# A change to a kernel

A Trainium2 kernel in Tile for eight cores. Each change is traced through the code before it is run; then its result is given, and at the end why.

## The inputs

From the reference program:

~~~python
kernel_name = 'mk_seq_preln_d1_jaxref_r8_4b14d4'
_drawn_inputs = setup_float32
def setup_float32(seed: int=0):
    np.random.seed(seed)
    _w = jnp.asarray
    def _L0_attn_setup():
        import jax, jax.numpy as jnp
        import numpy as np
        HEADS = 16
        def _fm(t):
            return jax.nn.elu(t) + 1.0
        key = jax.random.key(0)
        ks = jax.random.split(key, 9)
        B, N, D = (4, 1024, 128)
        s = 1.0 / np.sqrt(D)
        return {'x': jax.random.normal(ks[0], (B, N, D), dtype=jnp.float32), 'wq': jax.random.normal(ks[1], (D, D), dtype=jnp.float32) * s, 'bq': jnp.zeros((D,), dtype=jnp.float32), 'wk': jax.random.normal(ks[2], (D, D), dtype=jnp.float32) * s, 'bk': jnp.zeros((D,), dtype=jnp.float32), 'wv': jax.random.normal(ks[3], (D, D), dtype=jnp.float32) * s, 'bv': jnp.zeros((D,), dtype=jnp.float32), 'wo': jax.random.normal(ks[4], (D, D), dtype=jnp.float32) * s, 'bo': jnp.zeros((D,), dtype=jnp.float32)}
    _L0_attn_in = _L0_attn_setup()
    def _L0_ffn_setup():
        import jax, jax.numpy as jnp
        import numpy as np
        B, S, D, E, F = (2, 256, 128, 8, 512)
        key = jax.random.key(0)
        ks = jax.random.split(key, 4)
        return {'hidden_states': jax.random.normal(ks[0], (B, S, D), dtype=jnp.float32), 'Wr': jax.random.normal(ks[1], (D, E), dtype=jnp.float32) * (1.0 / np.sqrt(D)), 'W1': jax.random.normal(ks[2], (E, D, F), dtype=jnp.float32) * (1.0 / np.sqrt(D)), 'b1': jnp.zeros((E, F), dtype=jnp.float32), 'W2': jax.random.normal(ks[3], (E, F, D), dtype=jnp.float32) * (1.0 / np.sqrt(F)), 'b2': jnp.zeros((E, D), dtype=jnp.float32)}
    _L0_ffn_in = _L0_ffn_setup()
    _d = {'L0_attn_x': _L0_attn_in['x'], 'L0_attn_wq': _L0_attn_in['wq'], 'L0_attn_bq': _L0_attn_in['bq'], 'L0_attn_wk': _L0_attn_in['wk'], 'L0_attn_bk': _L0_attn_in['bk'], 'L0_attn_wv': _L0_attn_in['wv'], 'L0_attn_bv': _L0_attn_in['bv'], 'L0_attn_wo': _L0_attn_in['wo'], 'L0_attn_bo': _L0_attn_in['bo'], 'L0_ffn_Wr': _L0_ffn_in['Wr'], 'L0_ffn_W1': _L0_ffn_in['W1'], 'L0_ffn_b1': _L0_ffn_in['b1'], 'L0_ffn_W2': _L0_ffn_in['W2'], 'L0_ffn_b2': _L0_ffn_in['b2']}
    _x0 = _d['L0_attn_x']
    _d['L0_attn_x'] = jax.random.normal(jax.random.fold_in(jax.random.key(0), 1), (4, 512, 128), dtype=_x0.dtype)
    del _x0
    return _d
def setup_float32(seed=0):
    import zlib
    import numpy as np
    out = dict(_drawn_inputs(seed))
    spreads = {'L0_attn_bq': (0.0, 2.0),
     'L0_attn_bk': (0.0, 2.0),
     'L0_attn_bv': (0.0, 0.1),
     'L0_attn_bo': (0.0, 0.1),
     'L0_ffn_b1': (0.0, 0.314),
     'L0_ffn_b2': (0.0, 0.1)}
    factors = {}
    for name, (base, spread) in spreads.items():
        noise = np.random.default_rng([zlib.crc32(name.encode()), seed]).standard_normal(out[name].shape)
        drawn = base * np.exp(spread * noise) if base else spread * noise
        out[name] = jnp.asarray(drawn.astype(out[name].dtype))
    for name, factor in factors.items():
        out[name] = (out[name] * factor).astype(out[name].dtype)
    return out
def setup_inputs():
    return {k: jnp.asarray(v).astype(jnp.bfloat16) for k, v in setup_float32(0).items()}
~~~

## The kernel

This version passes the check below.

~~~python
from concourse import bass, libnrt, mybir
F32 = mybir.dt.float32
BF = mybir.dt.bfloat16
U32 = mybir.dt.uint32
I32 = mybir.dt.int32
ACT = mybir.ActivationFunctionType
ALU = mybir.AluOpType
AX = mybir.AxisListType
ENG = mybir.EngineType
CAP = 64
EPS_HI = 134 * 2.0**-27
CAP8_BITS = 0x44000000
def input_shard_spec():
    return {"L0_attn_x": (("core_a", "core_b"), None, None)}
def kernel(tc, ins, outs):
    nc = tc.nc
    out = outs[0]
    W = {k.replace("L0_attn_", "").replace("L0_ffn_", ""): v[tuple(slice(None) for _ in v.shape)] for k, v in ins.items()}
    V, S, T, G, Y = nc.vector, nc.scalar, nc.tensor, nc.gpsimd, nc.sync
    with tc.sbuf_pool(name="sb", bufs=1) as sb, tc.psum_pool(name="ps", bufs=1) as ps:
        def st(shape, dt=BF, name=None):
            return sb.tile(shape, dt, name=name, tag=name)
        def bank(b, shape, name, dt=F32):
            return ps.tile(shape, dt, name=name, tag=f"b{b}")
        with tc.manual_schedule(engines={ENG.PE, ENG.Activation, ENG.DVE, ENG.Pool, ENG.SP}):
            body(tc, nc, W, V, S, T, G, Y, st, bank, out)
def body(tc, nc, W, V, S, T, G, Y, st, bank, out):
    xa = st([128, 4, 128], name="xa")
    wkvq = st([128, 384], name="wkvq")
    wr = st([128, 8], name="wr")
    wo = st([128, 128], name="wo")
    bo = st([128, 1], name="bo")
    w1 = st([128, 8, 512], name="w1")
    w2 = st([128, 8, 512], name="w2")
    bkq = st([128, 256], name="bkq")
    b1 = st([128, 512], name="b1")
    b2 = st([128, 128], name="b2")
    row = st([128, 2, 8], name="row")
    vb1 = st([128, 256], name="vb1")
    Y.dma_start(out=xa[:], in_=W["x"][0].rearrange("(p j) d -> p j d", j=4))
    S.dma_start(out=wkvq[:, 0:128], in_=W["wk"])
    ones = st([128, 128], name="ones")
    eights = st([128, 128], name="eights")
    V.memset(ones[:], 1.0)
    V.memset(bkq[:], 0.0)
    V.memset(bkq[0:2, :], 1.0)
    V.memset(b1[:], 0.0)
    V.memset(b2[:], 0.0)
    ones4 = ones[:].unsqueeze(1).broadcast_to([128, 4, 128])
    Y.dma_start(out=bkq[0:1, 0:128], in_=W["bk"].unsqueeze(0))
    S.dma_start(out=wkvq[:, 256:384], in_=W["wq"])
    S.preload_act_table_set("natural_log_exp_and_others")
    Y.dma_start(out=bkq[0:1, 128:256], in_=W["bq"].unsqueeze(0))
    Y.dma_start(out=wo[:], in_=W["wo"])
    Y.dma_start(out=wr[:], in_=W["Wr"])
    Y.dma_start(out=wkvq[:, 128:256], in_=W["wv"])
    Y.dma_start(out=b1[0:8, :], in_=W["b1"])
    Y.dma_start(out=b2[0:8, :], in_=W["b2"])
    Y.dma_start(out=w1[:], in_=W["W1"].rearrange("e d f -> d e f"))
    Y.dma_start(out=w2[:], in_=W["W2"].rearrange("e (p c) d -> p e (c d)", c=4))
    epsc = st([128, 1], F32, name="epsc")
    neg1 = st([128, 1], F32, name="neg1")
    V.memset(epsc[:], 1e-5)
    V.memset(neg1[:], -1.0)
    CW = st([128, 272], name="CW")
    C, ident = CW[:, 0:128], CW[:, 128:256]
    G.affine_select(ident, ones[:], [[-1, 128]], ALU.is_equal, 0.0, base=0, channel_multiplier=1)
    G.dma_start(out=vb1[:, 0:128], in_=W["bv"].unsqueeze(0).broadcast_to([128, 128]))
    G.dma_start(out=bo[:], in_=W["bo"].unsqueeze(1))
    hpl = G.partition_id() % 2
    G.memset(vb1[:, 128:256], 1.0)
    bm = st([128, 128], name="bm")
    bmt = st([128, 128], name="bmt")
    G.affine_select(bmt[:].rearrange("p (a b) -> p a b", b=8), ones[:].rearrange("p (a b) -> p a b", b=8),
                    [[-8, 16], [0, 8]], ALU.is_ge, 0.0, base=0, channel_multiplier=1)
    G.affine_select(bm[:].rearrange("p (a b) -> p a b", b=8), bmt[:].rearrange("p (a b) -> p a b", b=8),
                    [[8, 16], [0, 8]], ALU.is_ge, 0.0, base=7, channel_multiplier=-1)
    every = [st([128, 8, 128], name=f"every{t}") for t in range(2)]
    V.tensor_scalar(C, ident, 1.0 / 128, None, ALU.subtract)
    V.memset(eights[:], 8.0)
    epsr = st([128, 128], name="epsr")
    V.memset(epsr[:], 0.0)
    V.memset(epsr[0:2, :], 1e-6 - EPS_HI)
    V.memset(epsr[0:1, :], EPS_HI)
    def spin(b, n, k=4):
        warm = bank(b, [128, 512], f"warm{nc.next_id()}")
        for _ in range(n):
            T.matmul(warm[:, 0:128 * k], ones[:], ones4[:, 0:k, :], start=True, stop=True)
    pT = [bank((1, 5)[g], [128, 2, 128], f"pT{g}", BF) for g in range(2)]
    pcwk = bank(0, [128, 128], "pcwk")
    pbk = bank(2, [128, 128], "pbk")
    pcwv = bank(6, [128, 256], "pcwv")
    wc = st([128, 384], name="wc")
    bk1 = st([128, 128], F32, name="bk1")
    stt = st([128, 4, 6], F32, name="stt")
    mv = st([128, 4, 2], F32, name="mv")
    lnv = st([128, 4], F32, name="lnv")
    rs = st([128, 4], F32, name="rs")
    rso = st([128, 2], name="rso")
    xT = st([128, 4, 128], name="xT")
    xs = st([128, 4, 128], name="xs")
    xoT = st([128, 2, 128], name="xoT")
    u1 = st([128, 4, 128], F32, name="u1")
    ek = st([128, 4, 128], name="ek")
    kf = st([128, 4, 128], name="kf")
    spin(7, 4, 4)
    spin(7, 1, 2)
    for j in range(2):
        T.transpose(pT[0][:, j, :], xa[:, j, :], ident)
    T.matmul(pcwk[:], C, wkvq[:, 0:128], start=True, stop=True)
    for j in range(2):
        T.transpose(pT[1][:, j, :], xa[:, 2 + j, :], ident)
    T.matmul(pbk[:], ones[:], bkq[:, 0:128], start=True, stop=True)
    spin(7, 1, 2)
    for j in range(4):
        V.bn_stats(stt[:, j, :], xa[:, j, :])
    for j in range(4):
        V.bn_aggr(mv[:, j, :], stt[:, j, :])
    V.tensor_copy(xT[:, 2:4, :], pT[1][:])
    S.copy(xT[:, 0:2, :], pT[0][:])
    S.copy(wc[:, 0:128], pcwk[:])
    S.copy(bk1[:], pbk[:])
    S.activation(lnv[:], mv[:, :, 1], ACT.Ln, bias=epsc[:], scale=1.0)
    S.activation(rs[:], lnv[:], ACT.Exp, scale=-0.5)
    pkk = [bank((3, 4)[g], [128, 2, 128], f"pkk{g}") for g in range(2)]
    for i in range(2):
        T.matmul(pkk[0][:, i, :], xT[:, i, :], wc[:, 0:128], start=True, stop=True)
    for i in range(2):
        T.matmul(pkk[1][:, i, :], xT[:, 2 + i, :], wc[:, 0:128], start=True, stop=True)
    T.matmul(pcwv[:, 128:256], C, wkvq[:, 256:384], start=True, stop=True)
    spin(7, 1, 4)
    G.tensor_copy(xoT[:], xT[:, bass.ds(hpl, 2, step=2), :])
    G.tensor_copy(rso[:], rs[:, bass.ds(hpl, 2, step=2)])
    def k_in(j):
        V.scalar_tensor_tensor(u1[:, j, :], pkk[j // 2][:, j % 2, :], rs[:, j:j + 1], bk1[:], ALU.mult, ALU.add)
    def k_exp(g):
        S.activation(ek[:, 2 * g:2 * g + 2, :], u1[:, 2 * g:2 * g + 2, :], ACT.Exp, bias=neg1[:], scale=1.0)
    def k_out(E, g):
        sl = slice(2 * g, 2 * g + 2)
        E.scalar_tensor_tensor(kf[:, sl, :], ek[:, sl, :], 1.0, u1[:, sl, :], ALU.min, ALU.max)
    def x_norm(j):
        G.tensor_scalar(xs[:, j, :], xa[:, j, :], rs[:, j:j + 1], None, ALU.mult)
    for j in range(4):
        k_in(j)
    for j in range(2, 4):
        x_norm(j)
    for j in range(2):
        S.activation(xs[:, j, :], xa[:, j, :], ACT.Copy, scale=rs[:, j:j + 1])
    k_exp(0)
    S.copy(wc[:, 256:384], pcwv[:, 128:256])
    k_exp(1)
    prs = bank(1, [128, 2, 128], "prs")
    pwT = bank(0, [128, 128], "pwT", BF)
    woT = st([128, 128], name="woT")
    pset = bank(2, [128, 8], "pset")
    xnT = st([128, 2, 128], name="xnT")
    pq = bank(5, [128, 2, 128], "pq")
    eq_ = st([128, 2, 128], name="eq_")
    qT = st([128, 2, 128], name="qT")
    WO = st([128, 264], name="WO")
    for t in range(2):
        T.matmul(prs[:, t, :], rso[:, t:t + 1].broadcast_to([128, 128]), ident, start=True, stop=True)
    T.matmul(pq[:], bkq[:, 128:256], ones4[:, 0:2, :], start=True, stop=False)
    T.matmul(pset[:], C, wr[:], start=True, stop=True)
    T.transpose(pwT[:], wo[:], ident)
    V.tensor_tensor(xnT[:], xoT[:], prs[:], ALU.mult)
    spin(7, 1, 4)
    T.matmul(pq[:], wc[:, 256:384], xnT[:], start=False, stop=True)
    T.matmul(pcwv[:, 0:128], C, wkvq[:, 128:256], start=True, stop=True)
    spin(7, 1, 1)
    k_out(V, 0)
    S.activation(eq_[:], pq[:], ACT.Exp, bias=neg1[:], scale=1.0)
    k_out(V, 1)
    V.tensor_copy(CW[:, 256:264], pset[:])
    V.tensor_tensor(CW[:, 264:272], pset[:], CW[:, 256:264], ALU.subtract)
    S.copy(woT[:], pwT[:])
    S.copy(wc[:, 128:256], pcwv[:, 0:128])
    V.scalar_tensor_tensor(qT[:], eq_[:], 1.0, pq[:], ALU.min, ALU.max)
    G.tensor_copy(WO[:, 128:256], wo[:])
    G.memset(row[:], 0.0)
    G.iota(row[0:1], [[0, 2], [1, 8]], base=-256, channel_multiplier=0, allow_small_or_imprecise_dtypes=True)
    io8 = st([128, 2, 8], U32, name="io8")
    G.iota(io8[:], [[0, 2], [1, 8]], base=0, channel_multiplier=0)
    up = st([128, 128], name="up")
    G.affine_select(up[:], eights[:], [[1, 128]], ALU.is_gt, 0.0, base=0, channel_multiplier=-1)
    ohs = st([128, 8, CAP], name="ohs")
    G.affine_select(ohs[:], ones[:, 0:CAP].unsqueeze(1).broadcast_to([128, 8, CAP]), [[1, 8], [0, CAP]], ALU.is_equal, 0.0,
                    base=0, channel_multiplier=-1)
    iosl = st([128, 8, CAP], name="iosl")
    G.iota(iosl[:], [[1, 8], [8, CAP]], base=-256, channel_multiplier=0, allow_small_or_imprecise_dtypes=True)
    iocol = st([128, 4], F32, name="iocol")
    G.iota(iocol[0:CAP, :], [[2, 4]], base=-256, channel_multiplier=8, allow_small_or_imprecise_dtypes=True)
    G.iota(iocol[CAP:128, :], [[2, 4]], base=-255, channel_multiplier=8, allow_small_or_imprecise_dtypes=True)
    pM = bank(7, [128, 128], "pM")
    pk0 = bank(4, [128, 128], "pk0")
    pk1 = bank(3, [128, 128], "pk1")
    MT = st([128, 128], name="MT")
    BD = st([128, 2, 128], name="BD")
    pset2 = bank(2, [128, 136], "pset2")
    for j in range(2):
        T.matmul(pM[:], xs[:, j, :], kf[:, j, :], start=(j == 0), stop=False)
    for i in range(2):
        T.matmul(pk1[:], kf[:, i, :], vb1[:, 128:256], start=(i == 0), stop=False)
    for i in range(2):
        T.matmul(pk0[:], kf[:, i, :], vb1[:, 0:128], start=(i == 0), stop=False)
    for j in range(2, 4):
        T.matmul(pM[:], xs[:, j, :], kf[:, j, :], start=False, stop=(j == 3))
    for i in range(2, 4):
        T.matmul(pk1[:], kf[:, i, :], vb1[:, 128:256], start=False, stop=(i == 3))
    for i in range(2, 4):
        T.matmul(pk0[:], kf[:, i, :], vb1[:, 0:128], start=False, stop=False)
    T.matmul(pset2[:, 0:128], woT[:], CW[:, 0:128], start=True, stop=True)
    T.matmul(pset2[:, 128:136], woT[:], CW[:, 256:264], start=True, stop=False)
    T.matmul(pset2[:, 128:136], woT[:], CW[:, 264:272], start=False, stop=True)
    pden = bank(5, [128, 2, 128], "pden")
    T.matmul(pden[:], epsr[:], ones4[:, 0:2, :], start=True, stop=False, skip_group_check=True)
    S.copy(MT[:], pM[:])
    S.copy(WO[:, 0:128], pset2[:, 0:128])
    S.copy(WO[:, 256:264], pset2[:, 128:136])
    V.tensor_tensor(BD[:, 1, :], pk1[:], bm[:], ALU.mult)
    T.matmul(pk0[:], MT[:], wc[:, 128:256], start=False, stop=True)
    V.tensor_tensor(BD[:, 0, :], pk0[:], bm[:], ALU.mult)
    p2 = [bank((0, 3)[t], [128, 256], f"p2{t}") for t in range(2)]
    plv = bank(6, [128, 8], "plv")
    plc = bank(7, [128, 8 + 16], "plc")
    pl = [plv[:, 0:8], plc[:, 0:8]]
    pcm = plc[:, 8:24]
    lz = st([128, 2, 128], F32, name="lz")
    zz = st([128, 2, 128], F32, name="zz")
    sc = st([128, 2, 128], name="sc")
    bob = bo[:].broadcast_to([128, 128])
    pnum = bank(1, [128, 2, 128], "pnum")
    for t in range(2):
        T.matmul(pden[:, t, :], BD[:, 1, :], qT[:, t, :], start=False, stop=True, skip_group_check=True)
    for t in range(2):
        T.matmul(pnum[:, t, :], BD[:, 0, :], qT[:, t, :], start=True, stop=True)
    for t in range(2):
        S.activation(lz[:, t, :], pden[:, t, :], ACT.Ln)
    for t in range(2):
        S.activation(zz[:, t, :], lz[:, t, :], ACT.Exp, scale=-1.0)
    for t in range(2):
        T.matmul(p2[t][:], xoT[:, t, :], CW[:, 0:256], start=True, stop=False, skip_group_check=True)
    for t in range(2):
        T.matmul(pl[t], xoT[:, t, :], CW[:, 256:264], start=True, stop=False, skip_group_check=True)
        T.matmul(pl[t], xoT[:, t, :], CW[:, 264:272], start=False, stop=False, skip_group_check=True)
    for t in range(2):
        T.matmul(p2[t][:], bob, CW[:, 0:256], start=False, stop=False, skip_group_check=True)
        T.matmul(pl[t], bob, CW[:, 256:264], start=False, stop=False, skip_group_check=True)
        T.matmul(pl[t], bob, CW[:, 264:272], start=False, stop=False, skip_group_check=True)
    T.matmul(pcm[:, 0:16], ones[:], row[:].rearrange("p a b -> p (a b)"), start=False, stop=False, skip_group_check=True)
    for t in range(2):
        V.tensor_tensor(sc[:, t, :], pnum[:, t, :], zz[:, t, :], ALU.mult)
    for t in range(2):
        T.matmul(pl[t], sc[:, t, :], WO[:, 256:264], start=False, stop=True, skip_group_check=True)
        T.matmul(p2[t][:], sc[:, t, :], WO[:, 0:256], start=False, stop=True, skip_group_check=True)
    sq = st([128, 2, 128], name="sq")
    ssq = st([128, 2], F32, name="ssq")
    ln2 = st([128, 2], F32, name="ln2")
    cm = st([128, 1], F32, name="cm")
    rn2 = st([128, 2], F32, name="rn2")
    hr = st([128, 2], F32, name="hr")
    l8 = st([128, 2, 8], F32, name="l8")
    ix = st([128, 2, 8], U32, name="ix")
    eqn = st([128, 2, 8], name="eqn")
    dl = st([128, 2, 8], F32, name="dl")
    vj = st([128, 2, 8], F32, name="vj")
    v = st([128, 2], F32, name="v")
    vb = st([128, 2], name="vb")
    xn2 = st([128, 2, 128], name="xn2")
    x2s = st([128, 2, 128], F32, name="x2s")
    P = [st([128, 2, 4, CAP], name=f"P{q}") for q in range(2)]
    PT = st([128, 4, 2, 128], name="PT")
    def hidden_bias(i, dst):
        for k in range(2):
            c = 2 * (i % 2) + k
            T.matmul(dst[:, k], b1[:, c::4], ohs[:, 4 * (i // 2):4 * (i // 2) + 4, :], start=(k == 0), stop=False, skip_group_check=True)
    pre = []
    def hidden_bank(b):
        pre.append(bank(b, [128, 2, 4, CAP], f"pre{b}"))
        hidden_bias(len(pre) - 1, pre[-1])
    hidden_bank(4)
    hidden_bank(2)
    for t in range(2):
        S.activation(sq[:, t, :], p2[t][:, 0:128], ACT.Square, accum_out=ssq[:, t:t + 1])
    for t in range(2):
        V.max(l8[:, t, :], pl[t])
    for t in range(2):
        V.max_index(ix[:, t, :], l8[:, t, :], pl[t])
    V.tensor_tensor(eqn[:], io8[:], ix[:, :, 0:1].broadcast_to([128, 2, 8]), ALU.is_equal)
    V.tensor_tensor(dl[:], l8[:], l8[:, :, 0:1].broadcast_to([128, 2, 8]), ALU.subtract)
    T.matmul(pcm[:, 0:8], up[:], eqn[:, 0, :], start=False, stop=True, skip_group_check=True)
    T.matmul(pcm[:, 8:16], up[:], eqn[:, 1, :], start=False, stop=False, skip_group_check=True)
    T.matmul(pcm[:, 8:16], eights[:], eqn[:, 0, :], start=False, stop=True, skip_group_check=True)
    ptot = bank(1, [128, 8], "ptot")
    for t in range(2):
        T.matmul(ptot[:], eights[:], eqn[:, t, :], start=(t == 0), stop=(t == 1))
    S.activation(ln2[:], ssq[:], ACT.Ln, bias=epsc[:], scale=1.0 / 128)
    S.activation(rn2[:], ln2[:], ACT.Exp, scale=-0.5)
    for t in range(2):
        S.activation(xn2[:, t, :], p2[t][:, 0:128], ACT.Copy, scale=rn2[:, t:t + 1])
    for t in range(2):
        V.scalar_tensor_tensor(vj[:, t, :], pcm[:, 8 * t:8 * t + 8], 1.0, eqn[:, t, :], ALU.mult, ALU.mult, accum_out=v[:, t:t + 1])
    S.preload_act_table_set("gelu_and_others")
    def dispatch(codes):
        for q in range(2):
            for t in range(2):
                V.tensor_scalar(P[q][:, t], iosl[:, 4 * q:4 * q + 4, :], codes[:, t:t + 1], None, ALU.is_equal)
    V.tensor_reduce(cm[:], ptot[:], AX.X, ALU.max)
    dispatch(v)
    G.tensor_copy(vb[:], v[:])
    def hidden(i, dst, src):
        for k in range(2):
            c = 2 * (i % 2) + k
            for j in range(4):
                e = 4 * (i // 2) + j
                T.matmul(dst[:, k, j, :], w1[:, e, c::4], src[:, e, :], start=False, stop=True, skip_group_check=True)
    def slot_bias(dst, g0, firsts):
        for k in range(len(dst)):
            g = g0 + k
            T.matmul(dst[k], ohs[:, 2 * g:2 * g + 2, :].rearrange("p a b -> p (a b)"), b2[:],
                     start=(k in firsts), stop=False, skip_group_check=True)
    def project(q, dst, src, c, js=range(4)):
        for j in js:
            e = 4 * q + j
            T.matmul(dst[e // 2][CAP * (e % 2):CAP * (e % 2) + CAP, :], src[:, c, j, :], w2[:, e, 128 * c:128 * c + 128],
                     start=False, stop=(c == 3), skip_group_check=True)
    hidden_bank(6)
    hidden_bank(7)
    pg = [bank((5, 1)[q], [128, 4, CAP], f"pg{q}") for q in range(2)]
    xe = st([128, 8, CAP], name="xe")
    for q in range(2):
        for t in range(2):
            T.matmul(pg[q][:], xn2[:, t, :], P[q][:, t], start=(t == 0), stop=(t == 1))
    ALLE = (ENG.PE, ENG.Activation, ENG.DVE, ENG.Pool, ENG.SP)
    regs = nc.alloc_registers("over", engines=ALLE)
    reg = {r.engine: r for r in regs}
    def load_most(e):
        nc.reg_load(reg[e], cm[0:1, 0:1].bitcast(I32))
    load_most(ENG.Pool)
    load_most(ENG.SP)
    V.tensor_copy(xe[:, 0:4, :], pg[0][:])
    V.tensor_copy(xe[:, 4:8, :], pg[1][:])
    V.tensor_scalar(hr[:], rn2[:], 0.5, None, ALU.mult)
    V.tensor_tensor(dl[:], dl[:], hr[:].unsqueeze(2).broadcast_to([128, 2, 8]), ALU.mult)
    th = st([128, 2, 8], F32, name="th")
    es = st([128, 2], F32, name="es")
    ta = st([128, 2, 8], F32, name="ta")
    tb = st([128, 2, 8], F32, name="tb")
    pmx = st([128, 2], F32, name="pmx")
    vr = st([128, 2, 128], name="vr")
    for t in range(2):
        G.memset(every[t][:], 0.0)
    h = [st([128, 4, 4, CAP], name=f"h{q}") for q in range(2)]
    osb = st([128, 4, 128], name="osb")
    pvr = bank(5, [128, 2, 128], "pvr")
    poA = bank(1, [128, 2, 128], "poA")
    for i in range(4):
        hidden(i, pre[i], xe)
        if i == 0:
            for t in range(2):
                T.matmul(pvr[:, t, :], vb[:, t:t + 1].broadcast_to([128, 128]), ident, start=True, stop=True)
            V.tensor_copy(vr[:], pvr[:])
        if i == 1:
            S.activation(th[:], dl[:], ACT.Tanh)
        if i == 2:
            load_most(ENG.Activation)
        if i < 3:
            S.activation(h[i // 2][:, 2 * (i % 2):2 * (i % 2) + 2], pre[i][:], ACT.Gelu)
    for m in range(2):
        S.activation(h[1][:, 2:4, 2 * m:2 * m + 2], pre[3][:, :, 2 * m:2 * m + 2], ACT.Gelu)
    poB = [bank((5, 4)[g], [128, 128], f"poB{g}") for g in range(2)]
    po = [poA[:, 0, :], poA[:, 1, :], poB[0][:], poB[1][:]]
    slot_bias(po[0:2], 0, (0,))
    slot_bias(po[2:4], 2, (0, 1))
    load_most(ENG.PE)
    for c in range(4):
        project(0, po, h[0], c)
    def match(g, dst, codes):
        V.tensor_scalar(dst[:, g], codes[:], iocol[:, g:g + 1], None, ALU.is_equal)
    V.tensor_scalar(ta[:], th[:], -1.0, 1.0, ALU.mult, ALU.add)
    match(0, PT, vr)
    V.reciprocal(ta[:], ta[:])
    match(1, PT, vr)
    load_most(ENG.DVE)
    V.scalar_tensor_tensor(tb[:], th[:], 1.0, ta[:], ALU.add, ALU.mult)
    V.tensor_reduce(es[:], tb[:], AX.X, ALU.add)
    match(2, PT, vr)
    V.reciprocal(pmx[:], es[:])
    match(3, PT, vr)
    V.tensor_copy(osb[:, 0:2, :], poA[:])
    y = st([128, 2, 128], name="y")
    yp = [bank((2, 7)[t], [128, 128], f"yp{t}") for t in range(2)]
    def combine(g):
        for t in range(2):
            T.matmul(yp[t][:], PT[:, g, t, :], osb[:, g, :], start=(g == 0), stop=(g == 3))
    for c in range(2):
        project(1, po, h[1], c)
    for m in range(2):
        for c in (2, 3):
            project(1, po, h[1], c, (2 * m, 2 * m + 1))
    V.tensor_copy(osb[:, 2, :], po[2])
    for t in range(2):
        S.copy(x2s[:, t, :], p2[t][:, 128:256])
    S.copy(osb[:, 3, :], po[3])
    combine(0)
    combine(1)
    combine(2)
    combine(3)
    vq = st([128, 2], F32, name="vq")
    vlo = st([128, 2], F32, name="vlo")
    vqb = st([128, 2], name="vqb")
    left = st([1, 1], I32, name="left")
    def more():
        V.tensor_scalar(vq[:], vq[:], -8.0 * CAP, None, ALU.add)
        V.tensor_scalar(vlo[:], vq[:], -256.0, -2048.0, ALU.is_lt, ALU.mult)
        V.tensor_tensor(vqb[:], vq[:], vlo[:], ALU.add)
        dispatch(vq)
        xe2 = st([128, 8, CAP], name="xe2")
        pg2 = bank(0, [128, 8, CAP], "pg2")
        for q in range(2):
            for t in range(2):
                T.matmul(pg2[:, 4 * q:4 * q + 4, :], xn2[:, t, :], P[q][:, t], start=(t == 0), stop=(t == 1))
        V.tensor_copy(xe2[:], pg2[:])
        h2 = [st([128, 4, 4, CAP], name=f"h2{q}") for q in range(2)]
        for i in range(4):
            pr = bank((3, 6)[i % 2], [128, 2, 4, CAP], f"pr{i}")
            hidden_bias(i, pr)
            hidden(i, pr, xe2)
            S.activation(h2[i // 2][:, 2 * (i % 2):2 * (i % 2) + 2], pr[:], ACT.Gelu)
        PT2 = st([128, 4, 2, 128], name="PT2")
        vr2 = st([128, 2, 128], name="vr2")
        pv2 = bank(0, [128, 2, 128], "pv2")
        for t in range(2):
            T.matmul(pv2[:, t, :], vqb[:, t:t + 1].broadcast_to([128, 128]), ident, start=True, stop=True)
        V.tensor_copy(vr2[:], pv2[:])
        for g in range(4):
            match(g, PT2, vr2)
        po2 = bank(3, [128, 4, 128], "po2")
        pos = [po2[:, g, :] for g in range(4)]
        slot_bias(pos, 0, (0,))
        for q in range(2):
            for c in range(4):
                project(q, pos, h2[q], c)
        osb2 = st([128, 4, 128], name="osb2")
        V.tensor_copy(osb2[:], po2[:])
        yp2 = bank(0, [128, 2, 128], "yp2")
        for t in range(2):
            for g in range(4):
                T.matmul(yp2[:, t, :], PT2[:, g, t, :], osb2[:, g, :], start=(g == 0), stop=(g == 3))
        for t in range(2):
            V.scalar_tensor_tensor(x2s[:, t, :], yp2[:, t, :], pmx[:, t:t + 1], x2s[:, t, :], ALU.mult, ALU.add)
    fv = nc.snap(regs, min_val=0, max_val=2**31 - 1)
    with tc.If(fv > CAP8_BITS):
        V.tensor_copy(left[:], cm[0:1, :])
        V.tensor_copy(vq[:], v[:])
        lv = nc.values_load(left[0:1, 0:1], min_val=1, max_val=8 * 256)
        with tc.For_i(1, (lv + (8 * CAP - 1)) // (8 * CAP), 1):
            more()
    for t in range(2):
        V.scalar_tensor_tensor(y[:, t, :], yp[t][:], pmx[:, t:t + 1], x2s[:, t, :], ALU.mult, ALU.add)
    with tc.collective(replica_groups=[list(range(8))], shared_outs=[every[0][:], every[1][:]], sems=2) as cc:
        for arm in tc.SwitchCoreId([ENG.Pool]):
            r = arm.logical % 8
            root = libnrt.PhysicalAddress.from_phys(
                libnrt.logical_to_physical_core_id(arm.logical - r, arm.node_id_4), node_id=arm.node_id_4)
            mask = libnrt.get_dma_mask_from_physical(arm.pa.phys, root.phys)
            for t in range(2):
                cc.remote_dma(every[t][:, r, :], y[:, t, :], remote_sem=cc.sems[t], pid=root.pnc,
                              routing_id=root.rid, dma_engine_mask=mask)
            if r == 0:
                for t in range(2):
                    cc.wait_inc(cc.sems[t], 96, acquire=[every[t][:]])
    for t in range(2):
        Y.dma_start(out=out.rearrange("b (p t h) d -> t p b (h d)", h=2, t=2)[t],
                    in_=every[t][:].rearrange("p (b h) d -> p b (h d)", h=2))
~~~

## The check

Each version is built for the chip and then run in the instruction-level simulator with its race detector on. The run must end, and the outputs must be finite and agree with the reference within bounds. A version can fail by a data race, a semaphore race, a deadlock, NaN or inf, wrong values, a read of memory that it has not written, or a refusal by the build. The simulator fills memory that was never written with NaN and refuses most reads of bytes that still belong to an earlier tile. Tile gives a tile its slot at its first write; tiles of one tag take their slots in the order in which the code first writes them, while other ready work may be reordered; a deadlock over slots is found when the kernel is built. The race detector takes semaphore waits and drains, with what follows from them, as order. Queue order serves between TensorE's matmuls and transposes, except in the row-tile case below; on another engine it does not order a compute instruction's write after an earlier compute instruction's read, whatever the distance. It also counts as data races, when nothing orders them, two engines on one PSUM bank and 32-partition quadrant, reads included; two matmuls from different row tiles of one tiling mode into one bank and quadrant; and two Pool instructions in which different Q7 cores both read or both write the same 16 partitions, the cores being counted from each operand's start partition. A wait on an engine's compute instruction covers its earlier compute instructions. Most reads of SBUF or PSUM bytes last written under another tensor's name are refused, padding included.

## Change 1, to the kernel above

~~~diff
--- before.py
+++ after.py
@@ -268,15 +268,14 @@
     vb = st([128, 2], name="vb")
     xn2 = st([128, 2, 128], name="xn2")
     x2s = st([128, 2, 128], F32, name="x2s")
-    P = [st([128, 2, 4, CAP], name=f"P{q}") for q in range(2)]
+    P = [st([128, 2, 2, CAP], name=f"P{g}") for g in range(4)]
     PT = st([128, 4, 2, 128], name="PT")
-    def hidden_bias(i, dst):
-        for k in range(2):
-            c = 2 * (i % 2) + k
-            T.matmul(dst[:, k], b1[:, c::4], ohs[:, 4 * (i // 2):4 * (i // 2) + 4, :], start=(k == 0), stop=False, skip_group_check=True)
+    def hidden_bias(g, dst):
+        for c in range(4):
+            T.matmul(dst[:, c], b1[:, c::4], ohs[:, 2 * g:2 * g + 2, :], start=(c == 0), stop=False, skip_group_check=True)
     pre = []
     def hidden_bank(b):
-        pre.append(bank(b, [128, 2, 4, CAP], f"pre{b}"))
+        pre.append(bank(b, [128, 4, 2, CAP], f"pre{b}"))
         hidden_bias(len(pre) - 1, pre[-1])
     hidden_bank(4)
     hidden_bank(2)
@@ -301,36 +300,38 @@
     for t in range(2):
         V.scalar_tensor_tensor(vj[:, t, :], pcm[:, 8 * t:8 * t + 8], 1.0, eqn[:, t, :], ALU.mult, ALU.mult, accum_out=v[:, t:t + 1])
     S.preload_act_table_set("gelu_and_others")
-    def dispatch(codes):
-        for q in range(2):
-            for t in range(2):
-                V.tensor_scalar(P[q][:, t], iosl[:, 4 * q:4 * q + 4, :], codes[:, t:t + 1], None, ALU.is_equal)
+    def place(g, t, codes):
+        V.tensor_scalar(P[g][:, t], iosl[:, 2 * g:2 * g + 2, :], codes[:, t:t + 1], None, ALU.is_equal)
     V.tensor_reduce(cm[:], ptot[:], AX.X, ALU.max)
-    dispatch(v)
+    for g in range(2):
+        for t in range(2):
+            place(g, t, v)
+    place(2, 0, v)
     G.tensor_copy(vb[:], v[:])
-    def hidden(i, dst, src):
-        for k in range(2):
-            c = 2 * (i % 2) + k
-            for j in range(4):
-                e = 4 * (i // 2) + j
-                T.matmul(dst[:, k, j, :], w1[:, e, c::4], src[:, e, :], start=False, stop=True, skip_group_check=True)
-    def slot_bias(dst, g0, firsts):
-        for k in range(len(dst)):
-            g = g0 + k
-            T.matmul(dst[k], ohs[:, 2 * g:2 * g + 2, :].rearrange("p a b -> p (a b)"), b2[:],
-                     start=(k in firsts), stop=False, skip_group_check=True)
-    def project(q, dst, src, c, js=range(4)):
-        for j in js:
-            e = 4 * q + j
-            T.matmul(dst[e // 2][CAP * (e % 2):CAP * (e % 2) + CAP, :], src[:, c, j, :], w2[:, e, 128 * c:128 * c + 128],
-                     start=False, stop=(c == 3), skip_group_check=True)
+    def hidden(g, dst, src):
+        for c in range(4):
+            for j in range(2):
+                T.matmul(dst[:, c, j, :], w1[:, 2 * g + j, c::4], src[:, 2 * g + j, :], start=False, stop=True, skip_group_check=True)
+    def slot_bias(dst, g, first):
+        T.matmul(dst, ohs[:, 2 * g:2 * g + 2, :].rearrange("p a b -> p (a b)"), b2[:],
+                 start=first, stop=False, skip_group_check=True)
+    def project(g, dst, src, cs=range(4)):
+        for c in cs:
+            for j in range(2):
+                T.matmul(dst[CAP * j:CAP * j + CAP, :], src[:, c, j, :], w2[:, 2 * g + j, 128 * c:128 * c + 128],
+                         start=False, stop=(c == 3), skip_group_check=True)
     hidden_bank(6)
     hidden_bank(7)
     pg = [bank((5, 1)[q], [128, 4, CAP], f"pg{q}") for q in range(2)]
     xe = st([128, 8, CAP], name="xe")
-    for q in range(2):
-        for t in range(2):
-            T.matmul(pg[q][:], xn2[:, t, :], P[q][:, t], start=(t == 0), stop=(t == 1))
+    def gather(g):
+        dst = pg[g // 2][:, 2 * (g % 2):2 * (g % 2) + 2, :]
+        for t in range(2):
+            T.matmul(dst, xn2[:, t, :], P[g][:, t], start=(g % 2 == 0 and t == 0), stop=(t == 1), skip_group_check=True)
+    def gathered(g):
+        V.tensor_copy(xe[:, 2 * g:2 * g + 2, :], pg[g // 2][:, 2 * (g % 2):2 * (g % 2) + 2, :])
+    gather(0)
+    gather(1)
     ALLE = (ENG.PE, ENG.Activation, ENG.DVE, ENG.Pool, ENG.SP)
     regs = nc.alloc_registers("over", engines=ALLE)
     reg = {r.engine: r for r in regs}
@@ -338,8 +339,13 @@
         nc.reg_load(reg[e], cm[0:1, 0:1].bitcast(I32))
     load_most(ENG.Pool)
     load_most(ENG.SP)
-    V.tensor_copy(xe[:, 0:4, :], pg[0][:])
-    V.tensor_copy(xe[:, 4:8, :], pg[1][:])
+    gathered(0)
+    gathered(1)
+    place(2, 1, v)
+    for t in range(2):
+        place(3, t, v)
+    gathered(2)
+    gathered(3)
     V.tensor_scalar(hr[:], rn2[:], 0.5, None, ALU.mult)
     V.tensor_tensor(dl[:], dl[:], hr[:].unsqueeze(2).broadcast_to([128, 2, 8]), ALU.mult)
     th = st([128, 2, 8], F32, name="th")
@@ -350,58 +356,59 @@
     vr = st([128, 2, 128], name="vr")
     for t in range(2):
         G.memset(every[t][:], 0.0)
-    h = [st([128, 4, 4, CAP], name=f"h{q}") for q in range(2)]
+    h = [st([128, 4, 2, CAP], name=f"h{g}") for g in range(4)]
     osb = st([128, 4, 128], name="osb")
     pvr = bank(5, [128, 2, 128], "pvr")
-    poA = bank(1, [128, 2, 128], "poA")
-    for i in range(4):
-        hidden(i, pre[i], xe)
-        if i == 0:
-            for t in range(2):
-                T.matmul(pvr[:, t, :], vb[:, t:t + 1].broadcast_to([128, 128]), ident, start=True, stop=True)
-            V.tensor_copy(vr[:], pvr[:])
-        if i == 1:
-            S.activation(th[:], dl[:], ACT.Tanh)
-        if i == 2:
-            load_most(ENG.Activation)
-        if i < 3:
-            S.activation(h[i // 2][:, 2 * (i % 2):2 * (i % 2) + 2], pre[i][:], ACT.Gelu)
+    hidden(0, pre[0], xe)
+    gather(2)
+    hidden(1, pre[1], xe)
+    gather(3)
+    for t in range(2):
+        T.matmul(pvr[:, t, :], vb[:, t:t + 1].broadcast_to([128, 128]), ident, start=True, stop=True)
+    hidden(2, pre[2], xe)
+    hidden(3, pre[3], xe)
+    V.tensor_copy(vr[:], pvr[:])
+    S.activation(h[0][:], pre[0][:], ACT.Gelu)
+    S.activation(h[1][:], pre[1][:], ACT.Gelu)
+    load_most(ENG.Activation)
+    S.activation(h[2][:], pre[2][:], ACT.Gelu)
     for m in range(2):
-        S.activation(h[1][:, 2:4, 2 * m:2 * m + 2], pre[3][:, :, 2 * m:2 * m + 2], ACT.Gelu)
-    poB = [bank((5, 4)[g], [128, 128], f"poB{g}") for g in range(2)]
-    po = [poA[:, 0, :], poA[:, 1, :], poB[0][:], poB[1][:]]
-    slot_bias(po[0:2], 0, (0,))
-    slot_bias(po[2:4], 2, (0, 1))
-    load_most(ENG.PE)
-    for c in range(4):
-        project(0, po, h[0], c)
+        S.activation(h[3][:, 2 * m:2 * m + 2], pre[3][:, 2 * m:2 * m + 2], ACT.Gelu)
+    S.activation(th[:], dl[:], ACT.Tanh)
     def match(g, dst, codes):
         V.tensor_scalar(dst[:, g], codes[:], iocol[:, g:g + 1], None, ALU.is_equal)
-    V.tensor_scalar(ta[:], th[:], -1.0, 1.0, ALU.mult, ALU.add)
-    match(0, PT, vr)
-    V.reciprocal(ta[:], ta[:])
-    match(1, PT, vr)
-    load_most(ENG.DVE)
-    V.scalar_tensor_tensor(tb[:], th[:], 1.0, ta[:], ALU.add, ALU.mult)
-    V.tensor_reduce(es[:], tb[:], AX.X, ALU.add)
-    match(2, PT, vr)
-    V.reciprocal(pmx[:], es[:])
-    match(3, PT, vr)
-    V.tensor_copy(osb[:, 0:2, :], poA[:])
+    po = [bank((1, 5, 4, 6)[g], [128, 128], f"po{g}") for g in range(4)]
     y = st([128, 2, 128], name="y")
     yp = [bank((2, 7)[t], [128, 128], f"yp{t}") for t in range(2)]
     def combine(g):
         for t in range(2):
             T.matmul(yp[t][:], PT[:, g, t, :], osb[:, g, :], start=(g == 0), stop=(g == 3))
-    for c in range(2):
-        project(1, po, h[1], c)
-    for m in range(2):
-        for c in (2, 3):
-            project(1, po, h[1], c, (2 * m, 2 * m + 1))
-    V.tensor_copy(osb[:, 2, :], po[2])
+    slot_bias(po[0][:], 0, True)
+    load_most(ENG.PE)
+    project(0, po[0], h[0])
+    slot_bias(po[1][:], 1, True)
+    project(1, po[1], h[1])
+    slot_bias(po[2][:], 2, True)
+    slot_bias(po[3][:], 3, True)
+    project(2, po[2], h[2])
+    project(3, po[3], h[3], (0, 1))
+    project(3, po[3], h[3], (2, 3))
+    match(0, PT, vr)
+    match(1, PT, vr)
+    load_most(ENG.DVE)
+    V.tensor_copy(osb[:, 0, :], po[0][:])
+    match(2, PT, vr)
+    match(3, PT, vr)
+    V.tensor_copy(osb[:, 1, :], po[1][:])
+    V.tensor_copy(osb[:, 2, :], po[2][:])
     for t in range(2):
         S.copy(x2s[:, t, :], p2[t][:, 128:256])
-    S.copy(osb[:, 3, :], po[3])
+    S.copy(osb[:, 3, :], po[3][:])
+    V.tensor_scalar(ta[:], th[:], -1.0, 1.0, ALU.mult, ALU.add)
+    V.reciprocal(ta[:], ta[:])
+    V.scalar_tensor_tensor(tb[:], th[:], 1.0, ta[:], ALU.add, ALU.mult)
+    V.tensor_reduce(es[:], tb[:], AX.X, ALU.add)
+    V.reciprocal(pmx[:], es[:])
     combine(0)
     combine(1)
     combine(2)
@@ -414,19 +421,21 @@
         V.tensor_scalar(vq[:], vq[:], -8.0 * CAP, None, ALU.add)
         V.tensor_scalar(vlo[:], vq[:], -256.0, -2048.0, ALU.is_lt, ALU.mult)
         V.tensor_tensor(vqb[:], vq[:], vlo[:], ALU.add)
-        dispatch(vq)
         xe2 = st([128, 8, CAP], name="xe2")
         pg2 = bank(0, [128, 8, CAP], "pg2")
-        for q in range(2):
+        for g in range(4):
             for t in range(2):
-                T.matmul(pg2[:, 4 * q:4 * q + 4, :], xn2[:, t, :], P[q][:, t], start=(t == 0), stop=(t == 1))
+                place(g, t, vq)
+        for g in range(4):
+            for t in range(2):
+                T.matmul(pg2[:, 2 * g:2 * g + 2, :], xn2[:, t, :], P[g][:, t], start=(t == 0), stop=(t == 1))
         V.tensor_copy(xe2[:], pg2[:])
-        h2 = [st([128, 4, 4, CAP], name=f"h2{q}") for q in range(2)]
-        for i in range(4):
-            pr = bank((3, 6)[i % 2], [128, 2, 4, CAP], f"pr{i}")
-            hidden_bias(i, pr)
-            hidden(i, pr, xe2)
-            S.activation(h2[i // 2][:, 2 * (i % 2):2 * (i % 2) + 2], pr[:], ACT.Gelu)
+        h2 = [st([128, 4, 2, CAP], name=f"h2{g}") for g in range(4)]
+        for g in range(4):
+            pr = bank((3, 6)[g % 2], [128, 4, 2, CAP], f"pr{g}")
+            hidden_bias(g, pr)
+            hidden(g, pr, xe2)
+            S.activation(h2[g][:], pr[:], ACT.Gelu)
         PT2 = st([128, 4, 2, 128], name="PT2")
         vr2 = st([128, 2, 128], name="vr2")
         pv2 = bank(0, [128, 2, 128], "pv2")
@@ -436,11 +445,9 @@
         for g in range(4):
             match(g, PT2, vr2)
         po2 = bank(3, [128, 4, 128], "po2")
-        pos = [po2[:, g, :] for g in range(4)]
-        slot_bias(pos, 0, (0,))
-        for q in range(2):
-            for c in range(4):
-                project(q, pos, h2[q], c)
+        for g in range(4):
+            slot_bias(po2[:, g, :], g, g == 0)
+            project(g, po2[:, g, :], h2[g])
         osb2 = st([128, 4, 128], name="osb2")
         V.tensor_copy(osb2[:], po2[:])
         yp2 = bank(0, [128, 2, 128], "yp2")
~~~

### Trace

1. The diff, hunk by hunk.
 - Hunk 1: `P` goes from two tiles `[128, 2, 4, CAP]` to four `[128, 2, 2, CAP]`. `hidden_bias` takes an expert pair `g` and loops c over 4. `pre` tiles become `[128, 4, 2, CAP]` on tags b4, b2, b6, b7.
 - Hunk 2: `dispatch` becomes `place(g, t, codes)`, and five of eight calls stay here. `hidden`, `slot_bias` and `project` work per pair. The gather matmuls become `gather(g)` into `pg[g // 2]` (tags b5, b1), and only `gather(0)` and `gather(1)` are called. `gathered(g)` copies PSUM to `xe`.
 - Hunk 3: `gathered(0)`, `gathered(1)`, three `place` calls, `gathered(2)`, `gathered(3)`.
 - Hunk 4: four `h` tiles; the PE stream is reordered with `gather(2)` and `gather(3)` inside; Tanh comes later; `po` has four tiles on b1, b5, b4, b6; the `match`, `osb` and `pmx` lines move.
 - Hunks 5 and 6: the overflow path `more()` uses the pair forms, with `pg2` on b0, `pr` on b3 and b6, and `po2` on b3.

2. Shapes in hunk 1. A `P` tile holds 2*2*64 bf16 values, 512 bytes per partition; four make 2048, as two of 1024 did. A `pre` tile has 4*2*64 = 512 fp32 values, exactly one 2 KiB bank. `dst[:, c]` covers 128 columns, and the moving operand `ohs[:, 2 * g:2 * g + 2, :]` has 128. Does `start=(c == 0)` lose the later slices? By the Trainium skill's PSUM page, the first matmul clears the bits of the whole bank, and a later one without the flag overwrites where the bit is clear. For c = 1, 2, 3 the columns are disjoint, so each bias is written, and `hidden` then adds. This place is sound.

3. `pre` against its readers. For g = 0, `hidden` writes `dst[:, c, j, :]` from `w1[:, j, c::4]` and `xe[:, j, :]`. For g = 3 it takes experts 6 and 7. The bias uses `ohs` rows 6 and 7 at those same columns, so the pairs agree.

4. The `place` calls. Hunk 2 runs (0,0), (0,1), (1,0), (1,1), (2,0); hunk 3 runs (2,1), (3,0), (3,1). All eight `P` slices are written by VectorE before hunk 4 reaches `gather(2)`, which reads `P[2][:, 0]` and `P[2][:, 1]`. No slice is missing.

5. The gather chain for pg[0]. `gather(0)` writes columns 0:2 of `pg[0]`, with start at t = 0; `gather(1)` writes columns 2:4 with start False throughout. On g = 1, t = 0 the bits of those columns are clear, so it overwrites, and t = 1 adds. Both precede `gathered(0)` and `gathered(1)` in the text, so the copies have a producer, and the tracker's same-bank rule separates PE from DVE on bank 5.

6. The chain for pg[1], in text order. After `gather(0)` and `gather(1)` come `load_most(ENG.Pool)`, `load_most(ENG.SP)`, then `gathered(0)`, `gathered(1)`, the three places, `gathered(2)`, `gathered(3)`. The first `gather(2)` stands in hunk 4, after `hidden(0, pre[0], xe)`; `gather(3)` stands after `hidden(1, pre[1], xe)`. `gathered(2)` executes `V.tensor_copy(xe[:, 4:6, :], pg[1][:, 0:2, :])`. Who has written `pg[1]` by then?

7. Testing that question. `pg[1]` is made by `bank(1, ...)` under the name `pg1`. Its only writers are `gather(2)` and `gather(3)`, since `g // 2 == 1` only for those. The removed block wrote both `pg` tiles before the copies; the new block writes only `pg[0]` there. So on the trace, at `gathered(2)`, `pg1` has no write at all. Dependencies come from access history in the order the code issues instructions, so the copy has no read-after-write edge to a later matmul. The later `gather(2)` instead gets a write-after-read edge on the copy.

8. Could per-engine streams rescue it, with DVE simply blocking until PE gets there? That would need a wait for an instruction traced later, and nothing printed adds one: no manual dependency, no semaphore. The previous holder of tag b1 is `ptot`, written by PE and read by `V.tensor_reduce(cm[:], ptot[:], ...)`. The bytes at bank 1 are thus at best `ptot`'s, 8 columns under another name, and `pnum`'s before that. `pg1` gets a slot only at its first write, which is later still. The copy reads bytes that `pg1` never wrote.

9. What follows downstream. `xe[:, 4:8, :]` would hold that content, and `hidden(2, ...)` and `hidden(3, ...)` would use it for experts 4 to 7. The real gather results in `pg1` are never copied afterwards: there is no further `gathered` call. Even if the read were tolerated, half the experts would get wrong inputs. The refused read comes before any output comparison.

10. Remaining tags, briefly. b5: `pg0`, `pvr`, `po1`; the `vr` copy precedes `po1`'s `slot_bias` in text. b4: `pre4`, then `po2`, after the Gelu of `pre[0]`. b6: `pre6`, then `po3`, after the Gelu of `pre[2]`. b2 and b7: `yp0` and `yp1` follow the Gelus of `pre[1]` and `pre[3]`. PE reaches `slot_bias(po[1][:], 1, True)` after `project(0, ...)`, with no cycle through ACT, whose Gelus wait on matmuls already queued.

11. `project` per pair: `dst[CAP * j:CAP * j + CAP, :]` puts experts at partitions 0:64 and 64:128, stop at c = 3; `h[g]` is `[128, 4, 2, CAP]`, indexed `[:, c, j, :]`. `slot_bias` starts each bank over 128 partitions first. The indices agree. `th` is written before `ta` reads it, and `pmx` before `y`.

12. `more()`: `pg2` takes 8*64 fp32 values, one bank; each pair's start clears bits only after the previous pair has finished its two matmuls, so no sum is lost. `po2` starts only at g = 0, and later slices overwrite. Here the eight `place` calls and the gathers all precede the copy, unlike the main path.

13. Weighing. The `pg1` read before its writers is in straight-line code and met on every schedule. Of the possible forms, a build refusal for reading an unallocated tile is the nearest rival; wrong values would need the read to be allowed. The expected result is a failure by a read of memory that `pg1` has not written.

Verdict before the run: it reads memory that it has not written, or goes out of bounds (chance of passing: 3 in 100).

### Result

The version read memory that it had not written, or went out of bounds.

~~~text
concourse.bass_interp.WorkerFailure: Worker process crashed during simulation: 1 (exit code 1), 2 (exit code 1), 3 (exit code 1), 4 (exit code 1), 5 (exit code 1), 6 (exit code 1), 7 (exit code 1), 8 (exit code 1)
Worker 1 raised RuntimeError: Attempt to read data for psum tensor pg1_408 (id: 34) accessed memory that's potentially conflicting with
- pnum_311 (line 24, id: 27)
- ptot_380 (line 24, id: 30)
~~~

## Trying a fix

Steps 6 to 8 found this fault: `pg1_408` in the message is `pg[1]`, and `pnum_311` and `ptot_380` are the earlier holders of tag b1. A repair must issue `gathered(2)` and `gathered(3)` after both gathers and before `hidden(2, pre[2], xe)`. The pair gathers can stay late.

~~~diff
--- before.py
+++ after.py
@@ -345,6 +345,4 @@
     for t in range(2):
         place(3, t, v)
-    gathered(2)
-    gathered(3)
     V.tensor_scalar(hr[:], rn2[:], 0.5, None, ALU.mult)
     V.tensor_tensor(dl[:], dl[:], hr[:].unsqueeze(2).broadcast_to([128, 2, 8]), ALU.mult)
@@ -364,4 +362,6 @@
     hidden(1, pre[1], xe)
     gather(3)
+    gathered(2)
+    gathered(3)
     for t in range(2):
         T.matmul(pvr[:, t, :], vb[:, t:t + 1].broadcast_to([128, 128]), ident, start=True, stop=True)
~~~

Both copies now follow the matmuls that fill `pg1`, and `hidden(2, ...)` and `hidden(3, ...)` follow the copies. VectorE reaches them after work that needs only `pg0`, so no wait cycle appears, and `po0` takes bank 1 after them. No tile or byte is added. The main risk is a second fault in the reordered tail or in `more()`, which the crash hid; the tag orders there read sound. Chance of passing: 88 in 100.

The patched version passed the check.

The run confirms the new order of copies and gathers on the check's inputs; it was not run on a chip, and no output shows whether `more()` ran. The patch cures the fault. "must issue `gathered(2)` and `gathered(3)` after both gathers and before `hidden(2, pre[2], xe)`" is stricter than needed: each copy has to follow its own gather and precede the `hidden` call of its own pair. "the earlier holders of tag b1": `pT0` and `prs` held it before those two. "work that needs only `pg0`": that work also reads `v`, `iosl`, `rn2` and `dl`.

## Why change 1 failed

The deciding rule, from the check, is that most reads of SBUF or PSUM bytes last written under another tensor's name are refused, and this VectorE copy is one of them. Tile tracks dependencies in the order in which the code issues instructions, so without a manual dependency a copy does not wait for a write of the tile it reads that is issued after it. Before the change one loop issued the matmuls into both `pg` tiles ahead of both copies into `xe`, so each copy had its producer.

A chip would be harmed (not run): nothing later copies the real gather results, so experts 4 to 7 would work on leftovers of `pnum` and `ptot`.

The trace in hindsight. Steps 6 and 7 decided it: they list the calls in order and show that `pg[1]` has no writer before `gathered(2)`. Step 8 names the last two earlier tenants of bank 1.

Step 7's write-after-read edge from the copy to the later `gather(2)` follows from the rule on issue order, but no printed line or message shows it. The result settles the doubt of step 13: the build did not refuse the kernel, and the simulator stopped at the read. The patched version keeps the shapes, tags and chains that steps 2 to 5 and 10 to 12 went through, and it passed.

To carry over. When a block of PSUM writes is split into per-group calls and some move later, check that each copy out of a tile still follows, in issue order, the call that writes that group.
